# Post-norm layer: rotary multi-query attention and a ternary-weight gated feed-forward

A Trainium2 kernel in Tile, and a series of changes to it. Each change is traced through the code, then its result is given.

The kernel walks 64 attention steps, one per batch, 128-column block of the projection (four heads) and 128-key tile, with `find_maxima` running `LEAD` steps ahead to supply each query's maximum. TensorE does the projections, scores, context sums and feed-forward products. ScalarE does exponentials and tanh, VectorE the maxima, rotary sums and statistics, and GpSimd sums exponentials and moves the weights being quantized to ternary values. `Fill` interleaves projection and feed-forward generators between the attention steps by a time budget, and `late` resumes short generators (`spread`, `normalize`, `feed`) one stage per slot. Matmuls and `nc.sync` moves are kept in program order, and tile slots per tag bound how far the rest may run ahead.

## The reference

~~~python
import numpy as np
import jax
import jax.numpy as jnp
def _softmax(x, axis=-1):
    return jax.nn.softmax(x, axis=axis)
def _gelu(x):
    return jax.nn.gelu(x, approximate=True)
def _silu(x):
    return jax.nn.silu(x)
def _sigmoid(x):
    return jax.nn.sigmoid(x)
def _layernorm(x, axis=-1, eps=1e-05):
    m = jnp.mean(x, axis=axis, keepdims=True)
    v = jnp.var(x, axis=axis, keepdims=True)
    return (x - m) / jnp.sqrt(v + eps)
def _scatter_add(tgt, idx, src, axis=0):
    return tgt.at[idx].add(src)
def _segment_sum(src, seg, n):
    return jax.ops.segment_sum(src, seg, n)
kernel_name = 'mk_seq_postln_d1_jaxref_r4_21fde0'
def setup_inputs(seed: int=0):
    np.random.seed(seed)
    _w = jnp.asarray
    def _L0_attn_setup():
        import jax, jax.numpy as jnp
        import numpy as np
        D_MODEL = 512
        NUM_HEADS = 16
        HEAD_DIM = D_MODEL // NUM_HEADS
        def _rotary(x, head_dim):
            T = x.shape[-2]
            pos = jnp.arange(T, dtype=jnp.float32)[:, None]
            dim = jnp.arange(head_dim // 2, dtype=jnp.float32)[None, :]
            angle = pos * (1.0 / jnp.power(10000.0, 2.0 * dim / head_dim))
            cos = jnp.cos(angle)
            sin = jnp.sin(angle)
            x1 = x[..., :head_dim // 2]
            x2 = x[..., head_dim // 2:]
            return jnp.concatenate([x1 * cos - x2 * sin, x2 * cos + x1 * sin], axis=-1)
        key = jax.random.key(seed)
        ks = jax.random.split(key, 9)
        B, T, D, H, HD = (2, 512, D_MODEL, NUM_HEADS, HEAD_DIM)
        s = 1.0 / np.sqrt(D)
        return {'x': jax.random.normal(ks[0], (B, T, D), jnp.float32), 'Wq': jax.random.normal(ks[1], (D, D), jnp.float32) * s, 'bq': jnp.zeros((D,), jnp.float32), 'Wk': jax.random.normal(ks[2], (D, HD), jnp.float32) * s, 'bk': jnp.zeros((HD,), jnp.float32), 'Wv': jax.random.normal(ks[3], (D, HD), jnp.float32) * s, 'bv': jnp.zeros((HD,), jnp.float32), 'Wo': jax.random.normal(ks[4], (D, D), jnp.float32) * s, 'bo': jnp.zeros((D,), jnp.float32)}
    _L0_attn_in = _L0_attn_setup()
    def _L0_ffn_setup():
        import jax, jax.numpy as jnp
        import numpy as np
        EPS = 1e-08
        def _quantize(w):
            gamma = jnp.mean(jnp.abs(w))
            return jnp.clip(jnp.round(w / (gamma + EPS)), -1.0, 1.0)
        def _bitlinear(x, w):
            return jnp.matmul(x, _quantize(w).T)
        key = jax.random.key(seed)
        k1, k2, k3, k4 = jax.random.split(key, 4)
        d, h = (512, 1408)
        x = jax.random.normal(k1, (4, 512, d), dtype=jnp.float32)
        w1 = jax.random.normal(k2, (h, d), dtype=jnp.float32)
        w2 = jax.random.normal(k3, (h, d), dtype=jnp.float32)
        w3 = jax.random.normal(k4, (d, h), dtype=jnp.float32)
        return {'x': x, 'w1': w1, 'w2': w2, 'w3': w3}
    _L0_ffn_in = _L0_ffn_setup()
    _d = {'L0_attn_x': _L0_attn_in['x'], 'L0_attn_Wq': _L0_attn_in['Wq'], 'L0_attn_bq': _L0_attn_in['bq'], 'L0_attn_Wk': _L0_attn_in['Wk'], 'L0_attn_bk': _L0_attn_in['bk'], 'L0_attn_Wv': _L0_attn_in['Wv'], 'L0_attn_bv': _L0_attn_in['bv'], 'L0_attn_Wo': _L0_attn_in['Wo'], 'L0_attn_bo': _L0_attn_in['bo'], 'L0_ffn_w1': _L0_ffn_in['w1'], 'L0_ffn_w2': _L0_ffn_in['w2'], 'L0_ffn_w3': _L0_ffn_in['w3']}
    _x0 = _d['L0_attn_x']
    _d['L0_attn_x'] = jax.random.normal(jax.random.fold_in(jax.random.key(seed), 1), (4, 512, 512), dtype=_x0.dtype)
    del _x0
    return _d
def reference(L0_attn_x, L0_attn_Wq, L0_attn_bq, L0_attn_Wk, L0_attn_bk, L0_attn_Wv, L0_attn_bv, L0_attn_Wo, L0_attn_bo, L0_ffn_w1, L0_ffn_w2, L0_ffn_w3):
    def _L0_attn_ref(x, Wq, bq, Wk, bk, Wv, bv, Wo, bo):
        import jax, jax.numpy as jnp
        import numpy as np
        D_MODEL = 512
        NUM_HEADS = 16
        HEAD_DIM = D_MODEL // NUM_HEADS
        def _rotary(x, head_dim):
            T = x.shape[-2]
            pos = jnp.arange(T, dtype=jnp.float32)[:, None]
            dim = jnp.arange(head_dim // 2, dtype=jnp.float32)[None, :]
            angle = pos * (1.0 / jnp.power(10000.0, 2.0 * dim / head_dim))
            cos = jnp.cos(angle)
            sin = jnp.sin(angle)
            x1 = x[..., :head_dim // 2]
            x2 = x[..., head_dim // 2:]
            return jnp.concatenate([x1 * cos - x2 * sin, x2 * cos + x1 * sin], axis=-1)
        B, T, D = x.shape
        H, HD = (NUM_HEADS, HEAD_DIM)
        q = (x @ Wq + bq).reshape(B, T, H, HD).transpose(0, 2, 1, 3)
        k = (x @ Wk + bk)[:, None]
        v = (x @ Wv + bv)[:, None]
        q = _rotary(q, HD)
        k = _rotary(k, HD)
        scores = jnp.einsum('bhqd,bhkd->bhqk', q, jnp.broadcast_to(k, (B, 1, T, HD))) / jnp.sqrt(jnp.float32(HD))
        attn = jax.nn.softmax(scores, axis=-1)
        ctx = jnp.einsum('bhqk,bhkd->bhqd', attn, jnp.broadcast_to(v, (B, 1, T, HD)))
        ctx = ctx.transpose(0, 2, 1, 3).reshape(B, T, D)
        return ctx @ Wo + bo
    def _L0_ffn_ref(x, w1, w2, w3):
        import jax, jax.numpy as jnp
        import numpy as np
        EPS = 1e-08
        def _quantize(w):
            gamma = jnp.mean(jnp.abs(w))
            return jnp.clip(jnp.round(w / (gamma + EPS)), -1.0, 1.0)
        def _bitlinear(x, w):
            return jnp.matmul(x, _quantize(w).T)
        x1 = _bitlinear(x, w1)
        x2 = _bitlinear(x, w2)
        hidden = jax.nn.sigmoid(x1) * x2
        return _bitlinear(hidden, w3)
    x = L0_attn_x
    x = _layernorm(x + _L0_attn_ref(x, L0_attn_Wq, L0_attn_bq, L0_attn_Wk, L0_attn_bk, L0_attn_Wv, L0_attn_bv, L0_attn_Wo, L0_attn_bo), axis=-1)
    x = _layernorm(x + _L0_ffn_ref(x, L0_ffn_w1, L0_ffn_w2, L0_ffn_w3), axis=-1)
    return x
_drawn_inputs = setup_inputs
def setup_inputs(seed=0):
    import zlib
    import numpy as np
    out = dict(_drawn_inputs(seed))
    spreads = {'L0_attn_bq': (0.0, 0.553),
     'L0_attn_bk': (0.0, 0.764),
     'L0_attn_bv': (0.0, 0.1),
     'L0_attn_bo': (0.0, 0.1)}
    factors = {}
    for name, (base, spread) in spreads.items():
        noise = np.random.default_rng([zlib.crc32(name.encode()), seed]).standard_normal(out[name].shape)
        drawn = base * np.exp(spread * noise) if base else spread * noise
        out[name] = jnp.asarray(drawn.astype(out[name].dtype))
    for name, factor in factors.items():
        out[name] = (out[name] * factor).astype(out[name].dtype)
    return out
~~~

## The kernel

This version passes the check below.

~~~python
from contextlib import ExitStack
import concourse.bass as bass
import concourse.tile as tile
from concourse import mybir
from concourse.bass import ts
from concourse.masks import make_identity
from concourse._compat import with_exitstack
F32 = mybir.dt.float32
F32R = mybir.dt.float32r
BF16 = mybir.dt.bfloat16
AF = mybir.ActivationFunctionType
ALU = mybir.AluOpType
AX = mybir.AxisListType
PSUM = bass.MemoryType.PSUM
DRAM = bass.MemoryType.DRAM
P = 128
HD = 32
HALF = HD // 2
LN_EPS = 1e-5
Q_EPS = 1e-8
@with_exitstack
def postln_block(
    ctx: ExitStack,
    tc: tile.TileContext,
    x: bass.AP,
    xT: bass.AP,
    wq: bass.AP,
    bq: bass.AP,
    wkv: bass.AP,
    bkv: bass.AP,
    wo: bass.AP,
    bo: bass.AP,
    wf: bass.AP,
    cos: bass.AP,
    sin: bass.AP,
    out: bass.AP,
):
    nc = tc.nc
    B, T, D = x.shape
    NC = D // P
    NT = T // P
    NF = wf.shape[1]
    NG = P // HD
    SCALE = 1.0 / float(HD) ** 0.5
    W = 512
    const = ctx.enter_context(tc.tile_pool(name="const", bufs=1))
    small = ctx.enter_context(tc.tile_pool(name="small", bufs=2))
    work = ctx.enter_context(tc.tile_pool(name="work", bufs=2))
    xp = ctx.enter_context(tc.tile_pool(name="xp", bufs=8))
    hp = ctx.enter_context(tc.tile_pool(name="hp", bufs=8))
    wp = ctx.enter_context(tc.tile_pool(name="wp", bufs=4))
    esp = ctx.enter_context(tc.tile_pool(name="esp", bufs=6))
    dram = ctx.enter_context(tc.tile_pool(name="dram", bufs=1, space=DRAM))
    ps_sc = ctx.enter_context(tc.tile_pool(name="ps_sc", bufs=2, space=PSUM))
    ps_acc = ctx.enter_context(tc.tile_pool(name="ps_acc", bufs=1, space=PSUM))
    ps_mm = ctx.enter_context(tc.tile_pool(name="ps_mm", bufs=2, space=PSUM))
    pin = tc.keep_in_program_order
    def mm(out, lhsT, rhs, start, stop):
        tc.keep_in_program_order(nc.tensor.matmul(out, lhsT=lhsT, rhs=rhs, start=start, stop=stop))
    def move(out, in_):
        pin(nc.sync.dma_start(out=out, in_=in_))
    def transpose(out, in_, identity):
        tc.keep_in_program_order(nc.tensor.transpose(out, in_, identity))
    ident = const.tile([P, P], F32, name="ident")
    make_identity(nc, ident)
    ones = const.tile([P, P], F32, name="ones")
    nc.gpsimd.memset(ones, 1.0)
    ones_r = const.tile([P, P], F32R, name="ones_r")
    nc.gpsimd.memset(ones_r.bitcast(F32), 1.0)
    eps_t = const.tile([P, 1], F32, name="eps_t")
    nc.gpsimd.memset(eps_t, LN_EPS)
    wkv_sb = const.tile([P, NC, P], F32, name="wkv_sb")
    wq_sb = const.tile([P, NC, D], F32, name="wq_sb")
    wo_sb = const.tile([P, NC, D], F32, name="wo_sb")
    bq_sb = const.tile([P, NC], F32, name="bq_sb")
    bkv_sb = const.tile([P, 1], F32, name="bkv_sb")
    bo_sb = const.tile([P, D], F32, name="bo_sb")
    cos_sb = const.tile([P, T], F32, name="cos_sb")
    sin_sb = const.tile([P, T], F32, name="sin_sb")
    class Batch:
        pass
    batches = [Batch() for _ in range(B)]
    def load_xT(b):
        batches[b].xT = work.tile([P, NC, T], F32, tag="xT", name="xT", bufs=1)
        for c in range(NC):
            move(batches[b].xT[:, c, :], xT[b, :, c, :])
    move(wkv_sb, wkv.rearrange("(c p) m -> p c m", p=P))
    load_xT(0)
    move(bkv_sb, bkv)
    move(bq_sb, bq)
    move(cos_sb, cos)
    move(sin_sb, sin)
    for c in range(NC):
        move(wq_sb[:, c, :], wq[ts(c, P), :])
    kept = [[dram.tile([P, W], F32R, name=f"w{m}_{f}") for f in range(NF)] for m in range(3)]
    def quantized():
        jobs = [(m, last, f) for m in range(3) for last in (False, True) for f in range(NF)]
        raws, part, hi = {}, {}, {}
        def load(k):
            if k < len(jobs):
                m, _, f = jobs[k]
                raws[k] = wp.tile([P, W], F32, tag="wd", name="raw", bufs=5)
                nc.gpsimd.dma_start(out=raws[k], in_=wf[m, f])
        AHEAD = 3
        for k in range(AHEAD):
            load(k)
        for k, (m, last, f) in enumerate(jobs):
            load(k + AHEAD)
            raw = raws.pop(k)
            if not last:
                if f == 0:
                    part[m] = small.tile([P, NF], F32, tag="part", name="part")
                junk = small.tile([P, W], BF16, tag="sgn", name="junk")
                pin(nc.scalar.activation(junk, raw, AF.Abs, accum_out=part[m][:, f : f + 1]))
                if f == NF - 1:
                    row = small.tile([P, 1], F32, tag="row", name="row")
                    nc.vector.tensor_reduce(row, part[m], AX.X, ALU.add)
                    pg = ps_mm.tile([P, 1], F32, tag="mm", name="pg")
                    mm(pg, ones, row, True, True)
                    gamma = small.tile([P, 1], F32, tag="gamma", name="gamma")
                    nc.vector.tensor_scalar(gamma, pg, 1.0 / (NF * W * P), Q_EPS, ALU.mult, ALU.add)
                    hi[m] = small.tile([P, 1], F32, tag="hi", name="hi")
                    nc.vector.tensor_scalar(hi[m], gamma, 0.5, None, ALU.mult)
            else:
                sgn = small.tile([P, W], BF16, tag="sgn", name="sgn")
                pin(nc.scalar.activation(sgn, raw, AF.Sign, bias=hi[m]))
                q = wp.tile([P, W], F32R, tag="wg", name="q")
                pin(nc.vector.scalar_tensor_tensor(q, raw, hi[m], sgn, ALU.is_gt, ALU.min))
                nc.gpsimd.dma_start(out=kept[m][f].bitcast(F32), in_=q.bitcast(F32))
            yield
    swap = [(i + HALF) % HD for i in range(HD)]
    def rotated(outs, src, bias, r, n, pool):
        w = work.tile([P, T], F32, tag="rot_b", name="w")
        a = work.tile([P, T], F32, tag="rot_c", name="a", bufs=1)
        if pool:
            nc.gpsimd.tensor_tensor(a[0:n], r[0:n], cos_sb[0:n], ALU.mult)
        else:
            nc.vector.scalar_tensor_tensor(a[0:n], src[0:n], bias[0:n], cos_sb[0:n], ALU.add, ALU.mult)
        nc.vector.stream_shuffle(w[0:n], r[0:n], swap)
        nc.vector.tensor_tensor(w[0:n], w[0:n], sin_sb[0:n], ALU.mult)
        for out, rows in outs:
            nc.vector.tensor_tensor(out, a[rows], w[rows], ALU.add)
    def project_in(b):
        s = batches[b]
        n = P - HD
        pk = ps_mm.tile([P, T], F32, tag="mm", name="pk")
        for c in range(NC):
            mm(pk, wkv_sb[:, c, :], s.xT[:, c, :], c == 0, c == NC - 1)
            if c == 1:
                yield -1.8
        kv = work.tile([P, T], F32, tag="rot_a", name="kv")
        nc.scalar.activation(kv, pk, AF.Identity, bias=bkv_sb)
        s.kT = work.tile([P, T], F32, tag="kT", name="kT", bufs=3)
        rotated(
            [(s.kT[0:n], slice(0, n)), (s.kT[n:P], slice(0, HD))], pk, bkv_sb, kv, n, b == 0
        )
        yield 1.8
        s.qT = []
        for c in range(NC):
            while 2 * NC + 2 <= b * NC + c and now - NT * (b * NC + c - 2 * NC - 2) < NT:
                yield 0
            pq = ps_mm.tile([P, T], F32, tag="mm", name="pq")
            for d in range(NC):
                mm(pq, wq_sb[:, d, ts(c, P)], s.xT[:, d, :], d == 0, d == NC - 1)
                if d == 1:
                    yield -1.8
            r = work.tile([P, T], F32, tag="rot_a", name="r")
            nc.scalar.activation(r, pq, AF.Identity, bias=bq_sb[:, c : c + 1])
            s.qT.append(work.tile([P, T], F32, tag="qT", name="qT", bufs=10))
            rotated(
                [(s.qT[c], slice(0, P))], pq, bq_sb[:, c : c + 1], r, P, b == 0
            )
            if c == 0:
                pv = ps_mm.tile([P, NT, HD], F32, tag="mm", name="pv")
                for t in range(NT):
                    transpose(pv[:, t, :], kv[n:P, ts(t, P)], ident[n:P, n:P])
                s.v = work.tile([P, NT, HD], F32, tag="v", name="v", bufs=3)
                nc.scalar.copy(s.v, pv)
            yield 1.8
        if b + 1 < B:
            load_xT(b + 1)
    def maxima(b, c, t):
        s = batches[b]
        if t == 0:
            s.mx[c] = small.tile([P, NG, NT], F32, tag="mx", name="mx")
        for j in range(2):
            ps = ps_sc.tile([P, 2, T], F32, tag="sc", name="ps")
            for i in range(2):
                rows = ts(2 * j + i, HD)
                mm(ps[:, i, :], s.qT[c][rows, ts(t, P)], s.kT[rows, :], True, True)
            with tc.high_priority():
                nc.vector.tensor_reduce(s.mx[c][:, 2 * j : 2 * j + 2, t], ps, AX.X, ALU.max)
    def spread(b, c):
        s = batches[b]
        pm = ps_mm.tile([NG * NT, P], F32, tag="mm", name="pm")
        transpose(pm, s.mx[c].rearrange("p i t -> p (i t)"), ident)
        m = small.tile([NG * NT, 2, P], F32R, tag="m", name="m")
        mH, mL = m[:, 0, :], m[:, 1, :]
        nc.scalar.mul(mH, pm, -1.0)
        nc.vector.scalar_tensor_tensor(mL, pm, -1.0, mH.bitcast(F32), ALU.mult, ALU.subtract)
        s.negm[c] = work.tile([P, T], F32R, tag="negm", name="negm", bufs=3)
        yield
        rows = dram.tile([2, NG, T], F32, tag="rows", name="rows", bufs=3)
        move(rows.rearrange("n i (t k) -> (i t) n k", k=P), m.bitcast(F32))
        yield
        for n in range(2):
            move(s.negm[c].bitcast(F32).rearrange("(i r) k -> i r k", r=HD)[:, n], rows[n])
        yield
    def scores(b, c, t):
        s = batches[b]
        pss = []
        for j in range(2):
            ps = ps_sc.tile([P, 2, T], F32, tag="sc", name="ps")
            pss.append(ps)
            for i in range(2):
                rows = ts(2 * j + i, HD)
                mm(ps[:, i, :], s.kT[rows, ts(t, P)], s.qT[c][rows, :], True, False)
        for j, ps in enumerate(pss):
            for i in range(2):
                rows = slice(HD * (2 * j + i), HD * (2 * j + i) + 2)
                mm(ps[:, i, :], ones_r[rows, :], s.negm[c][rows, :], False, True)
        es = []
        for j, ps in enumerate(pss):
            e = esp.tile([P, 2, T], F32, tag="es", name="es")
            with tc.high_priority():
                nc.scalar.activation(e, ps, AF.Exp, scale=SCALE)
            es.append(e)
        if b > 0:
            if t == 0:
                s.first = es
            elif t == 1:
                s.total = [work.tile([P, 2, T], F32, tag=f"total{j}", name="total", bufs=1) for j in range(2)]
                for j in range(2):
                    nc.gpsimd.tensor_tensor(s.total[j], s.first[j], es[j], ALU.add)
            else:
                for j in range(2):
                    nc.gpsimd.tensor_tensor(s.total[j], s.total[j], es[j], ALU.add)
        return es
    def columns(out, left, right, start, stop):
        for i in range(NG):
            mm(out[ts(i, HD), :], left, right[i // 2][:, i % 2, :], start, stop)
    def weigh(b, c, t, es):
        s = batches[b]
        if t == 0:
            s.acc = ps_acc.tile([P, T], F32, tag="acc", name="acc")
            s.ctxT[c] = work.tile([P, T], F32, tag="ctxT", name="ctxT", bufs=6)
        columns(s.acc, s.v[:, t, :], es, t == 0, t == NT - 1)
        if b == 0:
            if t == 0:
                s.den = ps_acc.tile([P, T], F32, tag="den", name="den")
            columns(s.den, ones[:, 0:HD], es, t == 0, t == NT - 1)
        if t == NT - 1:
            nc.scalar.copy(s.ctxT[c], s.acc)
    def normalize(b, c):
        s = batches[b]
        if b > 0:
            s.den = ps_acc.tile([P, T], F32, tag="den", name="den")
            columns(s.den, ones[:, 0:HD], s.total, True, True)
        sums = work.tile([P, T], F32, tag="sums", name="sums", bufs=1)
        nc.scalar.copy(sums, s.den)
        yield
        flat = [dram.tile([NG, T], F32, tag=f"flat{i}", name="flat", bufs=3) for i in range(2)]
        move(flat[0], sums.rearrange("(i r) k -> i r k", r=HD)[:, 0])
        yield
        few = small.tile([P, NG * T // P], F32, tag="few", name="few")
        move(few, flat[0].rearrange("i (r j) -> (i r) j", r=HD))
        yield
        pin(nc.vector.reciprocal(few, few))
        move(flat[1].rearrange("i (r j) -> (i r) j", r=HD), few)
        yield
        rden = work.tile([P, T], F32, tag="rden", name="rden", bufs=1)
        for i in range(NG):
            move(rden[ts(i, HD), :], flat[1][i].partition_broadcast(HD))
        yield
        pin(nc.vector.tensor_tensor(s.ctxT[c], s.ctxT[c], rden, ALU.mult))
        yield
    def layernorm(hs, mv):
        rstd = small.tile([P, NT], F32, tag="rstd", name="rstd")
        nc.scalar.activation(rstd, mv[:, :, 1], AF.Sqrt, bias=eps_t)
        nc.vector.reciprocal(rstd, rstd)
        shift = small.tile([P, NT], F32, tag="shift", name="shift")
        nc.vector.scalar_tensor_tensor(shift, mv[:, :, 0], -1.0, rstd, ALU.mult, ALU.mult)
        for t, h in enumerate(hs):
            nc.scalar.activation(
                h, h, AF.Identity, bias=shift[:, t : t + 1], scale=rstd[:, t : t + 1]
            )
    def stats(h, mv, t):
        st = small.tile([P, 6], F32, tag="st", name="st", bufs=4)
        nc.vector.bn_stats(st, h)
        nc.vector.bn_aggr(mv[:, t, :], st)
    def load_x(b):
        batches[b].x = []
        for t in range(NT):
            xt = xp.tile([P, D], F32, tag="x", name="xt")
            move(xt, x[b, ts(t, P), :])
            nc.gpsimd.tensor_tensor(xt, xt, bo_sb, ALU.add)
            batches[b].x.append(xt)
    def split(head, tail, whole):
        nc.scalar.copy(head, whole)
        nc.vector.tensor_tensor(tail, whole, head.bitcast(F32), ALU.subtract)
    def load_weight(m, f):
        tag, bufs = ("wd", 5) if m == 2 else ("wg", 4)
        w = wp.tile([P, W], F32R, tag=tag, name=tag, bufs=bufs)
        move(w.bitcast(F32), kept[m][f].bitcast(F32))
        return w
    def project_out(b):
        s = batches[b]
        mv = small.tile([P, NT, 2], F32, tag="mv", name="mv")
        for t in range(NT):
            po = ps_mm.tile([P, D], F32, tag="mm", name="po")
            for c in range(NC):
                mm(po, s.ctxT[c][:, ts(t, P)], wo_sb[:, c, :], c == 0, c == NC - 1)
                if c == 1:
                    yield -1.8
            nc.vector.tensor_tensor(s.x[t], s.x[t], po, ALU.add)
            stats(s.x[t], mv, t)
            if t == NT - 1:
                layernorm(s.x, mv)
            yield 1.8
        ready = slot + 2
        while slot < ready or (b and not batches[b - 1].y_done):
            yield 0
        s.y = [work.tile([P, NC, T], F32R, tag=f"y{i}", name=f"y{i}", bufs=1) for i in range(2)]
        s.y_done = False
        for t in range(NT):
            pt = ps_mm.tile([P, NC, P], F32, tag="mm", name="pt")
            for c in range(NC):
                transpose(pt[:, c, :], s.x[t][:, ts(c, P)], ident)
            split(s.y[0][:, :, ts(t, P)], s.y[1][:, :, ts(t, P)], pt)
            yield 0.9
        s.w = [load_weight(m, 0) for m in range(2)] + [load_weight(0, 1)]
        fill.add(feed_forward(b))
    def feed_forward(b):
        s = batches[b]
        mv = small.tile([P, NT, 2], F32, tag="mv2", name="mv2")
        after = [(m, f) for f in range(NF) for m in range(2)][3:]
        for first in range(0, NF, 4):
            fs = range(first, min(first + 4, NF))
            h, w3 = [], []
            for f in fs:
                ps = []
                for m in range(2):
                    w = s.w.pop(0).rearrange("p (c m) -> p c m", c=NC)
                    if after:
                        s.w.append(load_weight(*after.pop(0)))
                    g = ps_mm.tile([P, T], F32, tag="mm", name="gu")
                    for c in range(NC):
                        for i, part in enumerate(s.y):
                            mm(g, w[:, c, :], part[:, c, :], c == 0 and i == 0, c == NC - 1 and i == 1)
                    ps.append(g)
                    if m == 0:
                        th = work.tile([P, T], F32, tag="th", name="th")
                        nc.scalar.activation(th, g, AF.Tanh, scale=0.5)
                        yield 1.9
                w3.append(load_weight(2, f))
                hw = work.tile([P, T], F32, tag="hw", name="hw")
                nc.vector.scalar_tensor_tensor(hw, th, 1.0, ps[1], ALU.add, ALU.mult)
                parts = [hp.tile([P, T], F32R, tag="h", name=f"h{i}") for i in range(2)]
                split(*parts, hw)
                h.append(parts)
                s.y_done = f == NF - 1
                yield 1.9
            for t in range(NT):
                po = ps_mm.tile([P, D], F32, tag="mm", name="po")
                for n, w in enumerate(w3):
                    for i in range(2):
                        mm(
                            po,
                            h[n][i][:, ts(t, P)],
                            w,
                            n == 0 and i == 0,
                            n == len(w3) - 1 and i == 1,
                        )
                nc.vector.scalar_tensor_tensor(s.x[t], po, 0.5, s.x[t], ALU.mult, ALU.add)
                if fs[-1] == NF - 1:
                    stats(s.x[t], mv, t)
                    if t == NT - 1:
                        layernorm(s.x, mv)
                yield 0.24 * 2 * len(w3)
        for t in range(NT):
            move(out[b, ts(t, P), :], s.x[t])
    class Fill:
        def __init__(self):
            self.gens, self.urgent, self.due, self.turn, self.open = [], [], 0.0, True, None
        def add(self, gen):
            self.gens.append(gen)
        def next_of(self, gens):
            while gens:
                length = next(gens[0], None)
                if length is not None:
                    self.open = gens if length < 0 else None
                    return abs(length)
                gens.pop(0)
            return None
        def one(self):
            if self.open is not None:
                return self.next_of(self.open)
            kinds = (self.urgent, self.gens) if self.turn else (self.gens, self.urgent)
            for gens in kinds:
                length = self.next_of(gens)
                if length:
                    self.turn = gens is self.gens
                    return length
            return 0
        def draw(self, us):
            self.due += us
            while self.due > 0.9:
                length = self.one()
                if not length:
                    self.due = 0.0
                    break
                self.due -= length
    fill = Fill()
    weights = quantized()
    def quantize(n):
        for _ in range(n):
            next(weights, None)
    for s in batches:
        s.negm, s.mx, s.ctxT, s.qT = {}, {}, {}, []
    steps = [(b, c, t) for b in range(B) for c in range(NC) for t in range(NT)]
    LEAD = 6
    PER = NC * NT
    late = []
    slot = 0
    now = 0
    def next_slot(us):
        nonlocal slot
        slot += 1
        for entry in list(late):
            if slot >= entry[0] and next(entry[1], "end") == "end":
                late.remove(entry)
        fill.draw(us)
    def find_maxima(n):
        if n >= len(steps):
            return
        b, c, t = steps[n]
        while len(batches[b].qT) <= c:
            fill.one()
        maxima(b, c, t)
        if t == NT - 1:
            late.append((slot + 1, spread(b, c)))
    def feed(b):
        fill.urgent.append(project_out(b))
        yield
    fill.add(project_in(0))
    while not batches[0].qT:
        fill.one()
    for b in range(1, B):
        fill.add(project_in(b))
    for n in range(LEAD):
        find_maxima(n)
        quantize(2)
        next_slot(3.0)
        if n == 0:
            move(wo_sb, wo.rearrange("(c p) m -> p c m", p=P))
            move(bo_sb, bo.partition_broadcast(P))
    last = None
    for n, (b, c, t) in enumerate(steps):
        now = n
        pace = (1.8, 4.2, 4.8)[min(b, 2)]
        es = scores(b, c, t)
        if last is not None:
            weigh(*last)
        last = (b, c, t, es)
        if t == NT - 1:
            begin = slot + (4 if b else 3)
            late.append((begin, normalize(b, c)))
            if c == NC - 1:
                late.append((begin + 6, feed(b)))
                load_x(b)
        next_slot(0.4 * pace if b else 0)
        find_maxima(n + LEAD)
        quantize(4)
        next_slot(0.6 * pace if b else pace)
    weigh(*last)
    while late:
        next_slot(4.0)
    while fill.gens or fill.urgent:
        next_slot(4.0)
def kernel(
    L0_attn_x, L0_attn_Wq, L0_attn_bq, L0_attn_Wk, L0_attn_bk, L0_attn_Wv, L0_attn_bv,
    L0_attn_Wo, L0_attn_bo, L0_ffn_w1, L0_ffn_w2, L0_ffn_w3,
):
    import numpy as np
    import concourse.bacc as bacc
    from concourse.bass_utils import run_bass_kernel_spmd
    f32 = np.float32
    B, T, D = L0_attn_x.shape
    F = L0_ffn_w1.shape[0]
    NC, NF = D // P, F // P
    pos = np.arange(T, dtype=f32)[:, None]
    dim = np.arange(HALF, dtype=f32)[None, :]
    angle = pos * (f32(1.0) / np.power(f32(10000.0), f32(2.0) * dim / f32(HD)))
    c, s = np.cos(angle).T, np.sin(angle).T
    cos = np.tile(np.concatenate([c, c]), (P // HD, 1))
    sin = np.tile(np.concatenate([-s, s]), (P // HD, 1))
    def tiles(w):
        return np.asarray(w).reshape(NF, P, NC, P).transpose(0, 3, 2, 1).reshape(NF, P, D)
    wk, wv = np.asarray(L0_attn_Wk), np.asarray(L0_attn_Wv)
    bk, bv = np.asarray(L0_attn_bk), np.asarray(L0_attn_bv)
    ins = {
        "x": L0_attn_x,
        "xT": np.asarray(L0_attn_x).reshape(B, T, NC, P).transpose(0, 3, 2, 1),
        "wq": L0_attn_Wq,
        "bq": np.asarray(L0_attn_bq).reshape(-1, P).T,
        "wkv": np.concatenate([wk, wk, wk, wv], axis=1),
        "bkv": np.concatenate([bk, bk, bk, bv])[:, None],
        "wo": L0_attn_Wo,
        "bo": L0_attn_bo,
        "wf": np.stack(
            [tiles(L0_ffn_w1), tiles(L0_ffn_w2), np.asarray(L0_ffn_w3).T.reshape(NF, P, D)]
        ),
        "cos": cos,
        "sin": sin,
    }
    nc = bacc.Bacc("TRN2", target_bir_lowering=False, num_devices=1)
    arrays, args = {}, []
    for name, a in ins.items():
        a = np.ascontiguousarray(a)
        arrays[f"in_{name}"] = a
        args.append(
            nc.dram_tensor(f"in_{name}", a.shape, mybir.dt.from_np(a.dtype), kind="ExternalInput").ap()
        )
    args.append(nc.dram_tensor("out_0", L0_attn_x.shape, F32, kind="ExternalOutput").ap())
    with tile.TileContext(nc) as tc:
        postln_block(tc, *args)
    r = run_bass_kernel_spmd(nc, [arrays], core_ids=[0])
    return r.results[0]["out_0"]
~~~

## The check

Each version is built for the chip and then run in the instruction-level simulator with its race detector on. The run must end, and the outputs must be finite and agree with the reference within bounds. A version can fail by a data race (a PSUM bank conflict among them), a semaphore race, a deadlock, NaN or inf, wrong values, a read of memory that it has not written, or a refusal by the build. The simulator fills memory that was never written with NaN and refuses most reads of bytes that still belong to an earlier tile. Tile gives a tile its slot at its first write; tiles of one tag take their slots in the order in which the code first writes them, while other ready work may be reordered; a deadlock over slots is found when the kernel is built.

## Change 1, to the kernel above

~~~diff
--- before.py
+++ after.py
@@ -81,7 +81,7 @@
         pass
     batches = [Batch() for _ in range(B)]
     def load_xT(b):
-        batches[b].xT = work.tile([P, NC, T], F32, tag="xT", name="xT", bufs=1)
+        batches[b].xT = work.tile([P, NC, T], F32, tag="xT", name="xT")
         for c in range(NC):
             move(batches[b].xT[:, c, :], xT[b, :, c, :])
     move(wkv_sb, wkv.rearrange("(c p) m -> p c m", p=P))
@@ -92,9 +92,11 @@
     move(sin_sb, sin)
     for c in range(NC):
         move(wq_sb[:, c, :], wq[ts(c, P), :])
+    load_xT(1)
     kept = [[dram.tile([P, W], F32R, name=f"w{m}_{f}") for f in range(NF)] for m in range(3)]
     def quantized():
-        jobs = [(m, last, f) for m in range(3) for last in (False, True) for f in range(NF)]
+        order = ((0, False), (1, False), (0, True), (2, False), (1, True), (2, True))
+        jobs = [(m, last, f) for m, last in order for f in range(NF)]
         raws, part, hi = {}, {}, {}
         def load(k):
             if k < len(jobs):
@@ -109,10 +111,11 @@
             raw = raws.pop(k)
             if not last:
                 if f == 0:
-                    part[m] = small.tile([P, NF], F32, tag="part", name="part")
+                    part[m] = small.tile([P, NF], F32, tag="part", name="part", bufs=3)
                 junk = small.tile([P, W], BF16, tag="sgn", name="junk")
                 pin(nc.scalar.activation(junk, raw, AF.Abs, accum_out=part[m][:, f : f + 1]))
-                if f == NF - 1:
+            else:
+                if f == 0:
                     row = small.tile([P, 1], F32, tag="row", name="row")
                     nc.vector.tensor_reduce(row, part[m], AX.X, ALU.add)
                     pg = ps_mm.tile([P, 1], F32, tag="mm", name="pg")
@@ -121,7 +124,6 @@
                     nc.vector.tensor_scalar(gamma, pg, 1.0 / (NF * W * P), Q_EPS, ALU.mult, ALU.add)
                     hi[m] = small.tile([P, 1], F32, tag="hi", name="hi")
                     nc.vector.tensor_scalar(hi[m], gamma, 0.5, None, ALU.mult)
-            else:
                 sgn = small.tile([P, W], BF16, tag="sgn", name="sgn")
                 pin(nc.scalar.activation(sgn, raw, AF.Sign, bias=hi[m]))
                 q = wp.tile([P, W], F32R, tag="wg", name="q")
@@ -177,8 +179,8 @@
                 s.v = work.tile([P, NT, HD], F32, tag="v", name="v", bufs=3)
                 nc.scalar.copy(s.v, pv)
             yield 1.8
-        if b + 1 < B:
-            load_xT(b + 1)
+        if b + 2 < B:
+            load_xT(b + 2)
     def maxima(b, c, t):
         s = batches[b]
         if t == 0:
@@ -343,6 +345,8 @@
                     w = s.w.pop(0).rearrange("p (c m) -> p c m", c=NC)
                     if after:
                         s.w.append(load_weight(*after.pop(0)))
+                    if len(w3) < len(fs):
+                        w3.append(load_weight(2, fs[len(w3)]))
                     g = ps_mm.tile([P, T], F32, tag="mm", name="gu")
                     for c in range(NC):
                         for i, part in enumerate(s.y):
@@ -352,7 +356,6 @@
                         th = work.tile([P, T], F32, tag="th", name="th")
                         nc.scalar.activation(th, g, AF.Tanh, scale=0.5)
                         yield 1.9
-                w3.append(load_weight(2, f))
                 hw = work.tile([P, T], F32, tag="hw", name="hw")
                 nc.vector.scalar_tensor_tensor(hw, th, 1.0, ps[1], ALU.add, ALU.mult)
                 parts = [hp.tile([P, T], F32R, tag="h", name=f"h{i}") for i in range(2)]
@@ -377,8 +380,11 @@
                     if t == NT - 1:
                         layernorm(s.x, mv)
                 yield 0.24 * 2 * len(w3)
+        late.append((slot + 2, store(b)))
+    def store(b):
         for t in range(NT):
-            move(out[b, ts(t, P), :], s.x[t])
+            move(out[b, ts(t, P), :], batches[b].x[t])
+        yield
     class Fill:
         def __init__(self):
             self.gens, self.urgent, self.due, self.turn, self.open = [], [], 0.0, True, None
@@ -438,7 +444,7 @@
             fill.one()
         maxima(b, c, t)
         if t == NT - 1:
-            late.append((slot + 1, spread(b, c)))
+            late.append((slot + 2, spread(b, c)))
     def feed(b):
         fill.urgent.append(project_out(b))
         yield
@@ -475,7 +481,7 @@
     weigh(*last)
     while late:
         next_slot(4.0)
-    while fill.gens or fill.urgent:
+    while fill.gens or fill.urgent or late:
         next_slot(4.0)
 def kernel(
     L0_attn_x, L0_attn_Wq, L0_attn_bq, L0_attn_Wk, L0_attn_bk, L0_attn_Wv, L0_attn_bv,
~~~

The change gives tag `xT` two slots and loads batch 1 early, reorders the quantization passes, moves `w3` loads ahead, defers the output stores into `late`, and starts `spread` one slot later. Two things are to be checked: whether `spread(0, 0)` issues its writes of `s.negm[0]` before `scores(0, 0, 0)` reads it, and whether all SBUF pools fit a partition with the second `xT` slot.

Each pass of the `LEAD` loop calls `next_slot` once, so `find_maxima(3)` runs with `slot` at 3 and queues `spread(0, 0)` for slot 5. That generator needs three resumptions: one computes `m`, one stores `rows`, one issues the moves into `s.negm[c]`. Slots 5 and 6 give two, and `scores(0, 0, 0)` is traced next. Its matmuls read `negm` rows that nothing earlier has written. That alone would fail the check.

In `work`, `xT` now holds 2 × 8 KiB, `qT` 20, `y0` and `y1` 16, `ctxT` 12 and the other tags 43.5, together 107.5 KiB. `xp`, `hp` and `wp` add 16, 16 and 18. The large `const` tiles add 25.5, and `sgn` and `m` in `small` add 4, which makes 187 KiB.

The Trainium skill's page "SBUF — State Buffer" gives about 208 KiB usable per partition. `esp`, opened last of the SBUF pools, needs 6 × 4 = 24 KiB and finds no more than 21. Pools are placed during the build, so the build stops there.

Verdict: the build refuses it.

Result: the version was refused by the build.

~~~text
ValueError: Not enough space for pool "esp" with 24 kb per partition, max_allocated=0 in MemoryType.SB. There was 19.75 kb per partition left
  Pool allocated at kernel.py:52
  line 532, in kernel: postln_block(tc, *args)
~~~

## Change 2, to the kernel above

~~~diff
--- before.py
+++ after.py
@@ -157,8 +157,6 @@
         yield 1.8
         s.qT = []
         for c in range(NC):
-            while 2 * NC + 2 <= b * NC + c and now - NT * (b * NC + c - 2 * NC - 2) < NT:
-                yield 0
             pq = ps_mm.tile([P, T], F32, tag="mm", name="pq")
             for d in range(NC):
                 mm(pq, wq_sb[:, d, ts(c, P)], s.xT[:, d, :], d == 0, d == NC - 1)
~~~

The change removes the loop in `project_in` that held back later query projections until `now` reached a given step. Two things are to be checked: whether each `qT` tile beyond the tenth gets its slot from `scores` and `maxima` reads that do not wait on that tile's write, and whether the `mm` and `rot_c` slots keep turning over for the pinned matmuls while `rotated` waits.

Number the `qT` tiles 4b + c; tile i from 10 on needs the release of tile i − 10. Tiles 10 to 13 are written at steps 13, 15, 17 and 18, after `scores` last read tiles 0 to 3 at steps 3, 7, 11 and 15. Tile 14 comes in step 19, after that step's `scores(1, 0, 3)`, the last read of tile 4. Tile 15 comes in step 20, while `scores(1, 1, t)` reads tile 5 until step 23. Those matmuls use batch 1's tiles, and tile 15 has no reader before `find_maxima(60)` at step 54. No read waits on the write it releases.

In `rotated` only the last `tensor_tensor` needs a `qT` slot. `pq` is read by the activation and by the `scalar_tensor_tensor` into `a`, so its `mm` slot is released regardless. The `rot_c` slot for tile 15's `a` comes from tile 14's add, which needs only `scores(1, 0, 3)`, traced earlier. After tile 15 no call asks for `rot_c`, and its unpinned add lets other ready work pass.

Verdict: it passes the check.

Result: the version passed the check.

## Change 3, to the kernel above

~~~diff
--- before.py
+++ after.py
@@ -317,8 +317,9 @@
             if t == NT - 1:
                 layernorm(s.x, mv)
             yield 1.8
-        ready = slot + 2
-        while slot < ready or (b and not batches[b - 1].y_done):
+        yield 0
+        yield 0
+        while b and not batches[b - 1].y_done:
             yield 0
         s.y = [work.tile([P, NC, T], F32R, tag=f"y{i}", name=f"y{i}", bufs=1) for i in range(2)]
         s.y_done = False
@@ -395,13 +396,17 @@
         def one(self):
             if self.open is not None:
                 return self.next_of(self.open)
-            kinds = (self.urgent, self.gens) if self.turn else (self.gens, self.urgent)
-            for gens in kinds:
-                length = self.next_of(gens)
-                if length:
-                    self.turn = gens is self.gens
+            while True:
+                length = None
+                if self.urgent and self.turn:
+                    self.turn = False
+                    length = self.next_of(self.urgent)
+                    if length:
+                        return length
+                self.turn = True
+                length = self.next_of(self.gens)
+                if length is not None or not self.urgent:
                     return length
-            return 0
         def draw(self, us):
             self.due += us
             while self.due > 0.9:
~~~

The change replaces the slot-count wait in `project_out` with two `yield 0` steps and rewrites `Fill.one` as a loop alternating between `urgent` and `gens`. Two things are to be checked: whether the loop in `one` ends, and work still advances, for every mix of zero lengths and empty lists, and whether `project_out` reads `s.ctxT` early enough for later `weigh` calls to get `ctxT` slots.

A pass of `while True` goes round again only if `next_of(self.gens)` gives None while `urgent` is not empty; `turn` is then True, so the next pass resumes `project_out`. With `gens` empty that generator yields zero only at its two plain `yield 0` lines. Its `y_done` wait implies that `feed_forward(b - 1)` is still in `gens`, because `project_out(b - 1)` ended first and added it. When `project_out` ends, it adds `feed_forward(b)`, so `gens` is no longer empty. A zero from `project_in` returns at once with `turn` True, so `urgent` goes next. The loop ends and work advances.

`ctxT` tile 4b + c is first written by `weigh(b, c, 3)` at step 16b + 4c + 4, and with six slots tile i needs tile i − 6. `feed` fires for batches 0, 1 and 2 at slots 45, 78 and 110, in steps 19, 35 and 51. The `po` matmuls, 14.4 of budget in turns with `gens`, end in steps 24, 39 and 55. Tiles 6, 10 and 14 are written at steps 28, 44 and 60, behind those reads.

Verdict: it passes the check.

Result: the version passed the check.
